# A change to a kernel

A Trainium2 kernel in raw Bass. Each change is traced through the code before it is run; then its result is given, and at the end why.

## The inputs

From the reference program:

~~~python
kernel_name = 'mk_xattn_ffn_d1_seqx_r2_80f759'
_drawn_inputs = setup_inputs
def setup_inputs(seed: int=0):
    np.random.seed(seed)
    _w = jnp.asarray
    def _rec_inputs():
        import jax
        import jax.numpy as jnp
        _rk = jax.random.key(seed)
        x = -0.000125 + 0.9999 * jax.random.normal(jax.random.fold_in(_rk, 1), (8, 100, 512), jnp.float32)
        _lenS = 100 - jax.random.randint(jax.random.fold_in(_rk, 7), (8,), 0, max(1, 100 // 4) + 1, jnp.int32)
        _lenS2 = 722 - jax.random.randint(jax.random.fold_in(_rk, 8), (8,), 0, max(1, 722 // 4) + 1, jnp.int32)
        _ctx_1024P = jax.random.normal(jax.random.fold_in(_rk, 11), (8, 16, 512), jnp.float32)
        _ctx_1024c = jax.random.dirichlet(jax.random.fold_in(_rk, 511), 0.3 * jnp.ones((16,), jnp.float32), (8, 722))
        _ctx_1024t = jnp.einsum('bsk,bkd->bsd', _ctx_1024c, _ctx_1024P)
        _ctx_1024t = _ctx_1024t * jax.lax.rsqrt(jnp.mean(jnp.square(_ctx_1024t)) + 1e-12) * 0.953939
        ctx_1024 = -1.78809e-06 + 0.0312453 * (_ctx_1024t + 0.3 * jax.random.normal(jax.random.fold_in(_rk, 611), (8, 722, 512), jnp.float32))
        return (x, ctx_1024)
    x, ctx_1024 = _rec_inputs()
    def _L0_xattn_setup():
        import jax, jax.numpy as jnp
        import numpy as np
        E, T, H, F = (16, 1024, 512, 2048)
        key = jax.random.key(seed)
        kx, k1, k2, k3 = jax.random.split(key, 4)
        s = 1.0 / np.sqrt(H)
        return {'x': jax.random.normal(kx, (E, T, H), dtype=jnp.float32), 'w1': jax.random.normal(k1, (E, F, H), dtype=jnp.float32) * s, 'v1': jax.random.normal(k2, (E, F, H), dtype=jnp.float32) * s, 'w2': jax.random.normal(k3, (E, F, H), dtype=jnp.float32) * s}
    _L0_xattn_all = _L0_xattn_setup()
    _L0_xattn_in = {k: v for k, v in _L0_xattn_all.items() if k in ()}
    del _L0_xattn_all
    def _L0_ffn_setup():
        import jax, jax.numpy as jnp
        import numpy as np
        B, S, D, F, E = (2, 1024, 512, 1024, 16)
        key = jax.random.key(seed)
        k = jax.random.split(key, 4)
        scale1 = float(np.sqrt(2.0 / D))
        scale2 = float(np.sqrt(2.0 / F))
        return {'h': jax.random.normal(k[0], (B, S, D), dtype=jnp.float32), 'router_w': jax.random.normal(k[1], (D, E), dtype=jnp.float32) * (1.0 / np.sqrt(D)), 'w1': jax.random.normal(k[2], (E, D, F), dtype=jnp.float32) * scale1, 'b1': jnp.zeros((E, F), dtype=jnp.float32), 'w2': jax.random.normal(k[3], (E, F, D), dtype=jnp.float32) * scale2, 'b2': jnp.zeros((E, D), dtype=jnp.float32)}
    _L0_ffn_all = _L0_ffn_setup()
    _L0_ffn_in = {k: v for k, v in _L0_ffn_all.items() if k in ('router_w', 'w1', 'b1', 'w2', 'b2')}
    del _L0_ffn_all
    return {'x': x, 'ctx_1024': ctx_1024, 'L0_ffn_router_w': _L0_ffn_in['router_w'], 'L0_ffn_w1': _L0_ffn_in['w1'], 'L0_ffn_b1': _L0_ffn_in['b1'], 'L0_ffn_w2': _L0_ffn_in['w2'], 'L0_ffn_b2': _L0_ffn_in['b2']}
def setup_inputs(seed=0):
    import zlib
    import numpy as np
    out = dict(_drawn_inputs(seed))
    spreads = {'L0_ffn_b1': (0.0, 0.416), 'L0_ffn_b2': (0.0, 0.407)}
    factors = {}
    for name, (base, spread) in spreads.items():
        noise = np.random.default_rng([zlib.crc32(name.encode()), seed]).standard_normal(out[name].shape)
        drawn = base * np.exp(spread * noise) if base else spread * noise
        out[name] = jnp.asarray(drawn.astype(out[name].dtype))
    for name, factor in factors.items():
        out[name] = (out[name] * factor).astype(out[name].dtype)
    return out
~~~

## The kernel

This version passes the check below. Parts that the changes do not touch are left out, as marked.

~~~python
from contextlib import ExitStack
import numpy as np
import concourse.bass as bass
from concourse import mybir
F32 = mybir.dt.float32
I32 = mybir.dt.int32
U32 = mybir.dt.uint32
ALU = mybir.AluOpType
ACT = mybir.ActivationFunctionType
AX = mybir.AxisListType
P = 128
NB, T, D, S = 8, 100, 512, 722
E, F = 16, 1024
TOK = NB * T
KD = D // P
KF = F // P
SC = -(-S // P)
CW = [min(P, S - P * c) for c in range(SC)]
XS, CS = 96, 80
SA = 3 * P
XR = 3
U = 32
Q = 4
ROW = P + 4
EARLY = 4
RING = 8
NT = TOK // U - 1
FIX = 5
EB = FIX + 1
NU = 48
MOST = E + (TOK - E) // U
KH = KF // 2
SLOTS = 5
PART = 3 * D
WL = KD * F
EPS = 1e-5
FAR = float(1 << 16)
C_ID, C_NH = 0, P
C_ONE = C_NH + 1
C_TRI = C_ONE + P
C_EM = C_TRI + T
C_HS = C_EM + E
C_OFF = C_HS + E
C_THR = C_OFF + E
C_NU = C_THR + NT + 1
C_TC = C_NU + NU
C_TW = C_TC + P
C_FAR = C_TW + NB
C_ALL = C_FAR + 1
def shape_constants():
    c = np.zeros((P, C_ALL), np.float32)
    p, e = np.arange(P), np.arange(E)
    c[:, C_ID:C_ID + P] = np.eye(P)
    c[:, C_NH] = -0.5
    c[:, C_ONE:C_ONE + P] = 1
    c[:, C_TRI:C_TRI + T] = p[:, None] < np.arange(T)
    c[:, C_EM:C_EM + E] = e - E
    c[:, C_OFF:C_OFF + E] = U * (e < EARLY)
    c[:, C_THR:C_THR + NT + 1] = U * np.arange(NT + 1)
    c[:, C_THR] = -1
    c[:, C_NU:C_NU + NU] = np.arange(NU)
    c[:, C_TC:C_TC + P] = p % U
    c[:, C_TW:C_TW + NB] = Q * (p[:, None] + T * np.arange(NB)) - FAR
    c[:, C_FAR] = FAR + p // U
    return c
def build(nc, x, ctx_main, ctx_rest, ctxT_a, ctxT_b, router, w1, b1, w2, b2, consts, out):
    rows = nc.dram_tensor("rows", (TOK, Q * ROW), F32).ap()
    rows_q = rows.rearrange("n (j c) -> (n j) c", c=ROW)
    b2_q = nc.dram_tensor("b2_q", (Q, E, P), F32).ap()
    out_q = out.rearrange("b t (j d) -> (b t j) d", j=Q)
    with ExitStack() as stack:
        def sb(name, shape, dt=F32):
            return stack.enter_context(nc.sbuf_tensor(name, shape, dt))
        def sem(name):
            return stack.enter_context(nc.semaphore(name))
        def sems(name, n):
            return [sem(f"{name}{i}") for i in range(n)]
        W_early = sb("W_early", [P, SLOTS - 1, 2 * WL])
        area = sb("area", [P, 6 * PART])
        first_area = sb("first_area", [P, XR * D + D + KD * E])
        con = sb("con", [P, C_ALL])
        b1s, b2s = sb("b1s", [P, E, KF]), sb("b2s", [P, E, P])
        rc = sb("rc", [P, KD, E])
        xnT = sb("xnT", [P, KD, T])
        hidT = sb("hidT", [P, SC, T])
        xw = sb("xw", [T, 2, Q, ROW])
        x2T = sb("x2T", [P, KD, T])
        grow = sb("grow", [P, RING, ROW])
        res = sb("res", [P, P])
        unit = sb("unit", [P, 3 * KF * U])
        tb, rb, xT, rT = (sb(n, [P, P]) for n in ("tb", "rb", "xT", "rT"))
        tab_e, lin = sb("tab_e", [P, EARLY], U32), sb("lin", [P, NU], U32)
        idx = [sb(f"idx{i}", [P, 1], U32) for i in range(Q)]
        at = [sb(f"at{i}", [P, 1], U32) for i in range(2)]
        ends, border = sb("ends", [P, E + 1], I32), sb("border", [P, 2 * SLOTS + E + 1], I32)
        bn_x, ag_x, ve_x, rs_x = sb("bn_x", [T, 6]), sb("ag_x", [T, 2]), sb("ve_x", [T, 1]), sb("rs_x", [T, 1])
        bn_t, ag_t, ve_t = sb("bn_t", [T, 6]), sb("ag_t", [T, 2]), sb("ve_t", [T, 1])
        top, cand, who = sb("top", [T, 1]), sb("cand", [T, E]), sb("who", [T, 1])
        zt, gate, blank = (sb(n, [T, 1]) for n in ("zt", "gate", "blank"))
        hot_all, rank_tmp, rank = sb("hot_all", [T, NB, E]), sb("rank_tmp", [T, E]), sb("rank", [T, 1])
        over_tmp, quot_all, rest_all = sb("over_tmp", [T, NT]), sb("quot_all", [T, NB]), sb("rest_all", [T, NB])
        w_e, e_hot = sb("w_e", [T, EB]), sb("e_hot", [T, EB, EARLY])
        is_e, s_all, w_all, u_all = (sb(n, [T, NB]) for n in ("is_e", "s_all", "w_all", "u_all"))
        pad_now = sb("pad_now", [P, EARLY])
        n2, units, cinc, base = sb("n2", [P, E]), sb("units", [P, E]), sb("cinc", [P, E]), sb("base", [P, E])
        xin = first_area[:, 0:XR * D].rearrange("p (r d) -> p r d", r=XR)
        xn_all = first_area[:, XR * D:XR * D + D]
        xn = xn_all[0:T]
        hb0 = [unit[:, KH * U * i:KH * U * i + KH * U] for i in range(2)]
        hb = [unit[:, KH * U * (2 + i):KH * U * (3 + i)] for i in range(2)]
        hT = unit[:, 4 * KH * U:6 * KH * U].rearrange("p (c t) -> p c t", c=KF)
        tok_e = unit[0:T, 0:EB * P].rearrange("p (b q) -> p b q", b=EB)
        y = first_area[:, D:D + Q * P]
        tok_all = first_area[0:T, XR * D - NB * P + D:XR * D + D].rearrange("p (b q) -> p b q", b=NB)
        over = first_area[:, 0:E * (NT + 1)].rearrange("p (e n) -> p e n", e=E)
        rw = first_area[:, XR * D + D:XR * D + D + KD * E].rearrange("p (k e) -> p k e", k=KD)
        W = [W_early[:, s] for s in range(SLOTS - 1)] + [area[:, 0:2 * WL]]
        W1 = [w[:, 0:WL].rearrange("p (k f) -> p k f", k=KD) for w in W]
        W2 = [w[:, WL:2 * WL].rearrange("p (c d) -> p c d", c=KF) for w in W]
        def ctxT_part(n):
            at0, w = PART * (n % 3), (SA, S - SA)[n % 2]
            return area[:, at0:at0 + KD * w].rearrange("p (k s) -> p k s", k=KD)
        def ctx_part(n):
            at0 = PART * (3 + n % 3)
            return area[:, at0:at0 + PART].rearrange("p (c d) -> p c d", c=3)
        plan_hid = hidT[:, :, :].rearrange("p c t -> p (c t)")
        u_hot = plan_hid[0:T, 0:NB * NU].rearrange("p (b n) -> p b n", b=NB)
        hot_base = plan_hid[0:T, NB * NU:NB * NU + NB * E].rearrange("p (b e) -> p b e", b=NB)
        ident, neg_half, ones = con[:, C_ID:C_ID + P], con[0:T, C_NH:C_NH + 1], con[:, C_ONE:C_ONE + P]
        tri, e_low = con[0:T, C_TRI:C_TRI + T], con[0:T, C_EM:C_EM + E]
        hot_sum = con[0:T, C_HS:C_HS + E]
        off, thr = con[:, C_OFF:C_OFF + E], con[:, C_THR:C_THR + NT + 1]
        u_row, t_row = con[0:T, C_NU:C_NU + NU], con[0:T, C_TC:C_TC + P]
        tok_w, far_col = con[0:T, C_TW:C_TW + NB], con[:, C_FAR:C_FAR + 1]
        bank = [stack.enter_context(nc.psum_tensor(f"bank{i}", [P, 512], F32)) for i in range(8)]
        p_xa, p_xb, p_att, p_t, p_two, p_lg, p_h, p_y = bank
        p_hh, p_r = (p_h[:, 0:P], p_two[:, 0:P]), p_xb[:, 320:320 + P]
        p_lin, p_e = p_lg[:, 256:256 + NU], p_two[:, 384:384 + EARLY]
        p_rk, p_cnt, p_rc = p_lg[:, 64:64 + E], p_lg[:, 128:128 + E], p_lg[:, 192:192 + E]
        s_con0, s_con, s_bias = sem("s_con0"), sem("s_con"), sem("s_bias")
        s_x, s_T, s_C = sems("s_x_in", XR), sems("s_T", 3), sems("s_C", 3)
        s_b2q, s_r = sem("s_b2q"), sem("s_r")
        s_w = [sems(f"s_w{i}_", 4) for i in range(SLOTS)]
        s_row, s_er = sems("s_row", 2), sems("s_er", EARLY)
        s_g, s_done = sems("s_g", RING), sems("s_done", 2)
        s_xnps, s_xps, s_x2ps, s_lgps, s_rkps = sem("s_xnps"), sems("s_xps", 2), sem("s_x2ps"), sem("s_lgps"), sem("s_rkps")
        s_att0, s_att, s_rcps, s_cnt = sem("s_att0"), sem("s_att"), sem("s_rcps"), sem("s_cnt")
        s_gelu, s_xnT, s_x2T, s_tanh = sems("s_gelu", 2), sem("s_xnT"), sem("s_x2T"), sem("s_tanh")
# ... lines 149 to 156 left out
        s_plan, s_ends, s_blank = sem("s_plan"), sem("s_ends"), sem("s_blank")
        s_tab_e, s_lin = sem("s_tab_e"), sem("s_lin")
        s_tb0, s_tb, s_xT, s_res = sem("s_tb0"), sem("s_tb"), sem("s_xT"), sem("s_res")
        s_h, s_hc, s_hb, s_act = sems("s_h", 2), sems("s_hc", 2), sems("s_hb", 2), sems("s_act", 2)
        s_y, s_yo, s_yfree, s_idx, s_at, s_rows = (sem(n) for n in ("s_y", "s_yo", "s_yfree", "s_idx", "s_at", "s_rows"))
        s_apart_p = sem("s_apart_p")
        block = stack.enter_context(nc.Block())
        def t_count(n):
            return 16 * (n // 3 + 1)
        def c_count(n):
            return sum(48 if m % 2 else 16 for m in range(n % 3, n + 1, 3))
        def rows_landed(eng, b):
            eng.wait_ge(s_row[0], 16 * (b // 2 + 1))
            if b > 0:
                eng.wait_ge(s_row[1], 16 * ((b + 1) // 2))
        def end_of(eng, e):
            return eng.value_load(ends[0:1, e:e + 1], min_val=e + 1, max_val=MOST - (E - 1 - e))
        def border_at(eng, n):
            return eng.value_load(border[0:1, bass.ds(n, 1)], min_val=1, max_val=MOST + EARLY + 1)
        @block.sync
        def _(sp):
            def load_x(b):
                sp.dma_start(xin[0:XS, b % XR, :], x[b][0:XS]).then_inc(s_x[b % XR], 16)
                if b == 0:
                    return
                load_x_rest(b)
            def load_x_rest(b):
                sp.dma_start(xin[XS:T, b % XR, :], x[b][XS:T]).then_inc(s_x[b % XR], 16)
            def load_ctxT(n):
                sp.dma_start(ctxT_part(n), (ctxT_a, ctxT_b)[n % 2][n // 2]).then_inc(s_T[n % 3], 16)
            def load_ctx(n):
                if n % 2 == 0:
                    sp.dma_start(ctx_part(n), ctx_main[n // 2][:, 0:3, :]).then_inc(s_C[n % 3], 16)
                else:
                    rest = ctx_rest[n // 2]
                    sp.dma_start(ctx_part(n)[:, 0:2, :], ctx_main[n // 2][:, 3:5, :]).then_inc(s_C[n % 3], 16)
                    sp.dma_start(ctx_part(n)[0:CS, 2, :], rest[0:CS]).then_inc(s_C[n % 3], 16)
                    sp.dma_start(ctx_part(n)[CS:CW[-1], 2, :], rest[CS:CW[-1]]).then_inc(s_C[n % 3], 16)
            def load_w(e, piece):
                w, src = (W1, w1) if piece < 2 else (W2, w2)
                n = (KD, KF)[piece // 2] // 2
                h = piece % 2
                sp.dma_start(w[e % SLOTS][:, n * h:n * h + n], src[e][:, n * h:n * h + n]
                             ).then_inc(s_w[e % SLOTS][piece], 16)
# ... lines 201 to 250 left out
            for e in range(SLOTS, E):
                end = end_of(sp, e - SLOTS)
                sp.wait_ge(s_h[1], sp.snap(end + EARLY))
                load_w(e, 0)
                load_w(e, 1)
                sp.wait_ge(s_y, sp.snap(end + (EARLY + 1)))
                load_w(e, 2)
                load_w(e, 3)
        @block.tensor
        def _(pe):
            def transpose_xn(b):
                pe.wait_ge(s_xn, b + 1)
                for k in range(KD):
                    last = nc.tensor.transpose(p_t[:, T * k:T * k + T], xn[:, P * k:P * k + P], ident[0:T, 0:T])
                last.then_inc(s_xnps, 1)
            def hidden(b, c):
                n = 2 * b + c // 3
                if c % 3 == 0:
                    pe.wait_ge(s_T[n % 3], t_count(n))
                bank_c = (p_xa, p_xb)[c // 3]
                at0 = T * (c % 3)
                for k in range(KD):
                    last = nc.tensor.matmul(bank_c[0:CW[c], at0:at0 + T],
                                            ctxT_part(n)[:, k, P * (c % 3):P * (c % 3) + CW[c]], xnT[:, k, :],
                                            start=(k == 0), stop=(k == KD - 1))
                if c % 3 == 2:
                    last.then_inc(s_xps[c // 3], 1)
            def attention(b, c):
                n = 2 * b + c // 3
                if c % 3 == 0:
                    pe.wait_ge(s_C[n % 3], c_count(n))
                    pe.wait_ge(s_hid[c // 3], b + 1)
                last = nc.tensor.matmul(p_att[0:T, :], hidT[0:CW[c], c, :], ctx_part(n)[0:CW[c], c % 3, :],
                                        start=(c == 0), stop=(c == SC - 1))
                if c == 2:
                    last.then_inc(s_att0, 1)
                if c == SC - 1:
                    last.then_inc(s_att, 1)
            def transpose_x2(b):
                pe.wait_ge(s_x2, b + 1)
                for j in range(Q):
                    last = nc.tensor.transpose(p_t[:, T * j:T * j + T], xw[:, b % 2, j, 0:P], ident[0:T, 0:T])
                last.then_inc(s_x2ps, 1)
            def logits(b):
                pe.wait_ge(s_x2T, b + 1)
                for k in range(KD):
                    last = nc.tensor.matmul(p_lg[0:T, 0:E], x2T[:, k, :], rc[:, k, :],
                                            start=(k == 0), stop=(k == KD - 1))
                last.then_inc(s_lgps, 1)
            def ranks(b):
                pe.wait_ge(s_hot, b + 1)
                pe.wait_ge(s_sum, b + (b > FIX))
                nc.tensor.matmul(p_rk[0:T, :], tri, hot_all[:, b, :], start=True, stop=False)
                nc.tensor.matmul(p_rk[0:T, :], ones[0:T, 0:T], hot_sum, start=False, stop=True).then_inc(s_rkps, 1)
            def early_slots():
                pe.wait_ge(s_eslot, 1)
                for b in range(EB):
                    last = nc.tensor.matmul(p_e, tok_e[:, b, :], e_hot[:, b, :], start=(b == 0), stop=(b == EB - 1))
                last.then_inc(s_eps, 1)
            def all_slots():
                pe.wait_ge(s_tok, NB)
                pe.wait_ge(s_u, 1)
                for b in range(NB):
                    last = nc.tensor.matmul(p_lin, tok_all[:, b, :], u_hot[:, b, :], start=(b == 0), stop=(b == NB - 1))
                last.then_inc(s_linps, 1)
            def counts(summed):
                pe.wait_ge(s_sum, summed)
                nc.tensor.matmul(p_cnt, ones[0:T, :], hot_sum, start=True, stop=True).then_inc(s_cnt, 1)
            def last_counts():
                pe.wait_ge(s_hot, NB)
                pe.wait_ge(s_sum, NB)
                nc.tensor.matmul(p_cnt, ones[0:T, :], hot_sum, start=True, stop=False)
                nc.tensor.matmul(p_cnt, ones[0:T, :], hot_all[:, NB - 1, :], start=False, stop=True).then_inc(s_cnt, 1)
            def weights_of(e):
                if isinstance(e, int):
                    return e % SLOTS, 16 * (e // SLOTS) + 16
                slot, turn = e
                return slot, turn
            def first_layer(v, e, half):
                slot, landed = weights_of(e)
                if half == 0:
                    pe.wait_ge(s_xT, v)
                for k in range(KD):
                    if half == 0 and k % 2 == 0:
                        pe.wait_ge(s_w[slot][k // 2], landed)
                    w = W1[slot][:, k, :].rearrange("p (c q l) -> p q c l", c=KF, q=Q)
                    for q in range(Q):
# ... lines 338 to 341 left out
            def residual(v):
                pe.wait_ge(s_res, v)
                for q in range(Q):
                    last = nc.tensor.matmul(p_r[U * q:U * q + U, :], rT[:, U * q:U * q + U], ident,
                                            start=True, stop=True, tile_position=(0, U * q))
                last.then_inc(s_r, 1)
            def second_layer(v, e):
                second_half(v, e, 0)
                second_half(v, e, 1)
            def second_half(v, e, half):
                slot, landed = weights_of(e)
                if half == 0:
                    pe.wait_ge(s_yo, v)
                for c in range(KH * half, KH * half + KH):
                    if c % KH == 0:
                        pe.wait_ge(s_act[c // KH], v)
                        pe.wait_ge(s_w[slot][2 + c // KH], landed)
                    for q in range(Q):
                        last = nc.tensor.matmul(p_y[U * q:U * q + U, 0:P], hT[:, c, :],
# ... lines 361 to 366 left out
            for b in range(NB):
                pe.wait_ge(s_xnT, b + 1)
                if b == 0:
                    pe.wait_ge(s_zero, 1)
                else:
                    pe.wait_ge(s_hid[0], b)
                hidden(b, 0)
# ... lines 374 to 379 left out
                if b > 0:
                    logits(b - 1)
                    pe.wait_ge(s_hid[1], b)
                else:
                    pe.wait_ge(s_con, 16 + 16 * KD)
                    for k in range(KD):
# ... lines 386 to 407 left out
            def unit_of(e, v):
                first_layer(v, e, 0)
                first_layer(v, e, 1)
                residual(v)
                second_layer(v, e)
            def body(first, k):
                begin = border_at(pe, pe.snap(first + k))
                end = border_at(pe, pe.snap(first + (k + 1)))
                turn = pe.snap((first // SLOTS * 4 + SLOTS) // SLOTS * 16)
                with pe.Fori(begin, end) as v:
                    unit_of((k, turn), v)
            with pe.Fori(0, SLOTS + E, SLOTS) as first:
                body(first, 0)
                with pe.If(first < E):
                    pe.wait_ge(s_ends, 1)
                    body(first, 1)
                    with pe.If(first < 1):
                        all_slots()
                    body(first, 2)
                    body(first, 3)
                    with pe.If(first > 0):
                        body(first, SLOTS - 1)
        @block.scalar
        def _(act):
            def copy_rows(dst, src, wait, signal, b):
                act.wait_ge(wait, b + 1)
                nc.scalar.copy(dst[:, :, :], src[:, 0:KD * T].rearrange("p (k t) -> p k t", k=KD)).then_inc(signal, 1)
            def gelu_part(b, part):
                act.wait_ge(s_xps[part], b + 1)
                if b > 0:
                    act.wait_ge(s_att, b)
                nc.scalar.activation(hidT[:, 3 * part:3 * part + 3, :],
                                     (p_xa, p_xb)[part][:, 0:3 * T].rearrange("p (c t) -> p c t", c=3),
                                     ACT.Gelu_apprx_tanh).then_inc(s_gelu[part], 1)
            def gate_tanh(b):
                act.wait_ge(s_z, b + 1)
                nc.scalar.activation(gate[:, :], zt[:, :], ACT.Tanh, scale=0.5).then_inc(s_tanh, 1)
            def gelu_unit(v, half):
                act.wait_ge(s_hb[half], v)
                nc.scalar.activation(hT[:, KH * half:KH * half + KH, :],
                                     hb[half].rearrange("p (c t) -> p c t", c=KH), ACT.Gelu).then_inc(s_act[half], 1)
# ... lines 449 to 463 left out
            gelu_unit(1, 1)
            for j in range(1, EARLY):
                gelu_unit(j + 1, 0)
                gelu_unit(j + 1, 1)
            act.wait_ge(s_ends, 1)
            past = act.value_load(border[0:1, SLOTS + E:SLOTS + E + 1], min_val=E + EARLY + 1, max_val=MOST + EARLY + 1)
            with act.Fori(EARLY + 1, past) as v:
                gelu_unit(v, 0)
                gelu_unit(v, 1)
        @block.vector
        def _(dve):
            def x_stats(b):
                src = xin[0:T, b % XR, :]
                dve.wait_ge(s_x[b % XR], 32 * (b // XR) + 32)
                nc.vector.bn_stats(bn_x[:, :], src).then_inc(s_bnx, 1)
                dve.wait_ge(s_bnx, b + 1)
                nc.vector.bn_aggr(ag_x[:, :], bn_x[:, :]).then_inc(s_agx, 1)
                dve.wait_ge(s_agx, b + 1)
                nc.vector.tensor_scalar(ve_x[:, :], ag_x[:, 1:2], EPS, None, ALU.add).then_inc(s_vex, 1)
            def x_norm(b):
                dve.wait_ge(s_rsx, b + 1)
                if b > 0:
                    dve.wait_ge(s_xnps, b)
                nc.vector.tensor_scalar(xn, xin[0:T, b % XR, :], ag_x[:, 0:1], rs_x[:, 0:1], ALU.subtract, ALU.mult
                                        ).then_inc(s_xn, 1)
            def add_x2(b):
                dve.wait_ge(s_att, b + 1)
                if b > 1:
                    dve.wait_ge(s_row[b % 2], 16 * (b // 2))
                nc.vector.tensor_tensor(xw[:, b % 2, :, 0:P].rearrange("p g (k r) -> p g k r", k=KD),
                                        xin[0:T, b % XR, :].rearrange("p (k g r) -> p g k r", k=KD, g=Q),
                                        p_att[0:T, :].rearrange("p (k g r) -> p g k r", k=KD, g=Q), ALU.add
                                        ).then_inc(s_x2, 1)
            def x2_stats(b):
                dve.wait_ge(s_x2, b + 1)
                nc.vector.bn_stats(bn_t[:, :], xw[:, b % 2, :, 0:P]).then_inc(s_bnt, 1)
                dve.wait_ge(s_bnt, b + 1)
                nc.vector.bn_aggr(ag_t[:, :], bn_t[:, :]).then_inc(s_agt, 1)
                dve.wait_ge(s_agt, b + 1)
                nc.vector.tensor_scalar(ve_t[:, :], ag_t[:, 1:2], EPS, None, ALU.add).then_inc(s_vet, 1)
                nc.vector.tensor_copy(xw[:, b % 2, :, P + 1:P + 2], ag_t[:, 0:1].unsqueeze(1).to_broadcast([T, Q, 1]))
            def multiply(b, part):
                dve.wait_ge(s_gelu[part], b + 1)
                here = hidT[:, 3 * part:3 * part + 3, :]
                nc.vector.tensor_tensor(here, here, (p_xa, p_xb)[part][:, 0:3 * T].rearrange("p (c t) -> p c t", c=3),
                                        ALU.mult).then_inc(s_hid[part], 1)
            def route(b):
                dve.wait_ge(s_lgps, b + 1)
                nc.vector.tensor_reduce(top[:, :], p_lg[0:T, 0:E], AX.X, ALU.max).then_inc(s_top, 1)
                dve.wait_ge(s_top, b + 1)
                nc.vector.scalar_tensor_tensor(out=cand[:, :], in0=p_lg[0:T, 0:E], scalar=top[:, 0:1], in1=e_low,
                                               op0=ALU.is_ge, op1=ALU.mult).then_inc(s_cand, 1)
                dve.wait_ge(s_cand, b + 1)
                nc.vector.tensor_reduce(who[:, :], cand[:, :], AX.X, ALU.min).then_inc(s_who, 1)
                dve.wait_ge(s_who, b + 1)
                nc.vector.tensor_scalar(hot_all[:, b, :], e_low, who[:, 0:1], None, ALU.is_equal).then_inc(s_hot, 1)
                dve.wait_ge(s_rst, b + 1)
                nc.vector.tensor_tensor(zt[:, :], top[:, :], xw[:, b % 2, 0, P + 2:P + 3], ALU.mult).then_inc(s_z, 1)
            def place_rows(b):
                dve.wait_ge(s_rkps, b + 1)
                nc.vector.tensor_tensor_reduce(rank_tmp[:, :], p_rk[0:T, :], hot_all[:, b, :], 1.0, 0.0,
                                               ALU.mult, ALU.add, rank[:, :]).then_inc(s_rank, 1)
                if b + 1 < NB:
                    nc.vector.tensor_tensor(hot_sum, hot_sum, hot_all[:, b, :], ALU.add).then_inc(s_sum, 1)
                dve.wait_ge(s_rank, b + 1)
                nc.vector.tensor_scalar(over_tmp[:, :], thr[0:T, 1:NT + 1], rank[:, 0:1], None, ALU.is_le
                                        ).then_inc(s_over, 1)
                dve.wait_ge(s_over, b + 1)
                nc.vector.tensor_reduce(quot_all[:, b:b + 1], over_tmp[:, :], AX.X, ALU.add).then_inc(s_quot, 1)
                dve.wait_ge(s_quot, b + 1)
                nc.vector.tensor_scalar(rest_all[:, b:b + 1], quot_all[:, b:b + 1], -float(U), rank[:, 0:1],
                                        ALU.mult, ALU.add).then_inc(s_rest, 1)
            def write_gate(b):
                dve.wait_ge(s_tanh, b + 1)
                nc.vector.tensor_scalar(xw[:, b % 2, :, P + 3:P + 4], gate[:, 0:1].unsqueeze(1).to_broadcast([T, Q, 1]),
                                        0.5, 0.5, ALU.mult, ALU.add).then_inc(s_gate, 1)
            def fix_early():
                dve.wait_ge(s_cnt, 1)
                nc.vector.tensor_scalar(pad_now[:, :], p_cnt[:, 0:EARLY], float(U), -1.0, ALU.min, ALU.mult
                                        ).then_inc(s_plan, 1)
                dve.wait_ge(s_plan, 1)
                nc.vector.scalar_tensor_tensor(out=hot_sum[0:1, 0:EARLY], in0=pad_now[0:1, :], scalar=float(U),
                                               in1=hot_sum[0:1, 0:EARLY], op0=ALU.add, op1=ALU.add).then_inc(s_sum, 1)
            def early_tokens():
                dve.wait_ge(s_rest, EB)
                nc.vector.scalar_tensor_tensor(out=w_e[:, :], in0=quot_all[:, 0:EB], scalar=0.0, in1=tok_w[:, 0:EB],
                                               op0=ALU.is_equal, op1=ALU.mult).then_inc(s_we, 1)
                nc.vector.tensor_tensor(tok_e, t_row.unsqueeze(1).to_broadcast([T, EB, P]),
                                        rest_all[:, 0:EB].unsqueeze(2).to_broadcast([T, EB, P]), ALU.is_equal)
                dve.wait_ge(s_we, 1)
                nc.vector.tensor_tensor(e_hot[:, :, :], hot_all[:, 0:EB, 0:EARLY],
                                        w_e[:, :].unsqueeze(2).to_broadcast([T, EB, EARLY]), ALU.mult
                                        ).then_inc(s_eslot, 1)
            def early_table():
                dve.wait_ge(s_eps, 1)
                nc.vector.tensor_scalar(tab_e[:, :], p_e, far_col, None, ALU.add).then_inc(s_tab_e, 1)
            def plan_ends():
                dve.wait_ge(s_cnt, 2)
                nc.vector.tensor_tensor(n2[:, :], p_cnt, off, ALU.subtract).then_inc(s_plan, 1)
                dve.wait_ge(s_plan, 2)
                nc.vector.tensor_tensor(over, n2[:, :].unsqueeze(2).to_broadcast([P, E, NT + 1]),
                                        thr.unsqueeze(1).to_broadcast([P, E, NT + 1]), ALU.is_gt).then_inc(s_plan, 1)
                dve.wait_ge(s_plan, 3)
                nc.vector.tensor_reduce(units[:, :], over, AX.X, ALU.add).then_inc(s_plan, 1)
                dve.wait_ge(s_plan, 4)
                nc.vector.tensor_tensor_scan(cinc[:, :], ones[:, 0:E], units[:, :], 0.0, ALU.mult, ALU.add
                                             ).then_inc(s_plan, 1)
                dve.wait_ge(s_plan, 5)
                nc.vector.tensor_scalar(border[:, SLOTS + 1:SLOTS + 1 + E], cinc[:, :], float(EARLY + 1), None, ALU.add
                                        ).then_inc(s_ends, 1)
                nc.vector.tensor_copy(ends[:, 0:E], cinc[:, :]).then_inc(s_ends, 1)
                nc.vector.tensor_scalar(ends[:, E:E + 1], cinc[:, E - 1:E], -float(RING), None, ALU.add).then_inc(s_ends, 1)
                nc.vector.tensor_tensor(base[:, :], cinc[:, :], units[:, :], ALU.subtract).then_inc(s_plan, 1)
            def token_weights(b0, n, done):
                to = slice(b0, b0 + n)
                dve.wait_ge(s_rest, b0 + n)
                nc.vector.tensor_reduce(is_e[:, to], hot_all[:, to, 0:EARLY], AX.X, ALU.add).then_inc(s_weight, 1)
                dve.wait_ge(s_weight, done + 1)
                nc.vector.tensor_tensor(s_all[:, to], quot_all[:, to], is_e[:, to], ALU.subtract).then_inc(s_weight, 1)
                dve.wait_ge(s_weight, done + 2)
                nc.vector.scalar_tensor_tensor(out=w_all[:, to], in0=s_all[:, to], scalar=0.0, in1=tok_w[:, to],
                                               op0=ALU.is_ge, op1=ALU.mult).then_inc(s_weight, 1)
                dve.wait_ge(s_weight, done + 3)
                for b in range(b0, b0 + n):
                    nc.vector.tensor_scalar(tok_all[:, b, :], t_row, rest_all[:, b:b + 1], w_all[:, b:b + 1],
                                            ALU.is_equal, ALU.mult).then_inc(s_tok, 1)
            def plan_units():
                dve.wait_ge(s_plan, 6)
                nc.vector.tensor_tensor(hot_base, hot_all[:, :, :], base[0:T, :].unsqueeze(1).to_broadcast([T, NB, E]),
                                        ALU.mult).then_inc(s_plan, 1)
                dve.wait_ge(s_plan, 7)
                nc.vector.tensor_reduce(u_all[:, :], hot_base, AX.X, ALU.add).then_inc(s_plan, 1)
                dve.wait_ge(s_plan, 8)
                nc.vector.tensor_tensor(u_all[:, :], u_all[:, :], s_all[:, :], ALU.add).then_inc(s_plan, 1)
                dve.wait_ge(s_plan, 9)
                nc.vector.tensor_tensor(u_hot, u_row.unsqueeze(1).to_broadcast([T, NB, NU]),
                                        u_all[:, :].unsqueeze(2).to_broadcast([T, NB, NU]), ALU.is_equal
                                        ).then_inc(s_u, 1)
            def unit_table():
                dve.wait_ge(s_linps, 1)
                nc.vector.tensor_scalar(lin[:, :], p_lin, far_col, None, ALU.add).then_inc(s_lin, 1)
            def of(x):
                return x if isinstance(x, int) else dve.snap(x)
            def row_of(j):
                at0 = of(j % RING) * ROW
                flat = grow[:, :, :].rearrange("p r c -> p (r c)")
                return lambda lo, n: flat[:, bass.ds(at0 + lo, n)]
            def fetch(j, signal):
                row = row_of(j)
                nc.vector.tensor_scalar(tb[:, :], row(0, P), row(P + 1, 1), row(P + 2, 1), ALU.subtract, ALU.mult)
                nc.vector.tensor_copy(rb[:, :], row(0, P)).then_inc(signal, 1)
            def turn_tokens(signal, v):
                dve.wait_ge(signal, v)
                nc.vector.transpose(xT[:, :], tb[:, :]).then_inc(s_xT, 1)
            def b1_of(e):
                if isinstance(e, int):
                    return b1s[:, e, :]
                return b1s[:, :, :].rearrange("p e c -> p (e c)")[:, bass.ds(dve.snap(e * KF), KF)]
            def b2_of(e):
                if isinstance(e, int):
                    return b2s[:, e, :]
                return b2s[:, :, :].rearrange("p e c -> p (e c)")[:, bass.ds(dve.snap(e * P), P)]
            def hidden(v, e, half):
                dve.wait_ge(s_h[half], v)
                nc.vector.transpose(hb0[half], p_hh[half]).then_inc(s_hc[half], 1)
                dve.wait_ge(s_hc[half], v)
                nc.vector.tensor_tensor(hb[half].rearrange("p (n t) -> p n t", n=KH),
                                        hb0[half].rearrange("p (n t) -> p n t", n=KH),
                                        b1_of(e).rearrange("p (n h) -> p h n", h=2)[:, half, :].unsqueeze(2
                                                           ).to_broadcast([P, KH, U]), ALU.add).then_inc(s_hb[half], 1)
            def residual(j, v, e):
                dve.wait_ge(s_r, v)
                nc.vector.transpose(rT[:, :], rb[:, :])
                nc.vector.scalar_tensor_tensor(out=res[:, :], in0=b2_of(e), scalar=row_of(j)(P + 3, 1), in1=p_r,
                                               op0=ALU.mult, op1=ALU.add).then_inc(s_res, 1)
            def finish(j, v):
                dve.wait_ge(s_y, v)
                dve.wait_ge(s_yfree, v)
                dve.wait_ge(s_res, v)
                to = of(j % Q) * P
                nc.vector.scalar_tensor_tensor(out=y[:, bass.ds(to, P)], in0=p_y[:, 0:P], scalar=row_of(j)(P + 3, 1),
                                               in1=res[:, :], op0=ALU.mult, op1=ALU.add).then_inc(s_yo, 1)
            dve.sem_inc(s_yo, 1)
            dve.sem_inc(s_y, 1)
            nc.vector.memset(p_xb[U * 2:P, 2 * T:3 * T], 0.0).then_inc(s_zero, 1)
            nc.vector.memset(xw[:, :, :, P:P + 1], 0.0)
            nc.vector.memset(blank[:, :], 0.0)
            for n in range(SLOTS + 1):
                nc.vector.memset(border[:, n:n + 1], min(n, EARLY) + 1)
            nc.vector.memset(first_area[3 * U:P, 0:XR * D + D], 0.0).then_inc(s_zero, 1)
            dve.wait_ge(s_zero, 2)
            x_stats(0)
            x_norm(0)
            dve.wait_ge(s_rcps, 1)
            nc.vector.scalar_tensor_tensor(out=rc[:, :, :], in0=p_rc.unsqueeze(1).to_broadcast([P, KD, E]),
                                           scalar=-1.0 / D, in1=rw, op0=ALU.mult, op1=ALU.add).then_inc(s_rc, 1)
            dve.wait_ge(s_con, 16 + 16 * KD)
            for b in range(NB):
# ... lines 662 to 708 left out
            fetch(2, s_tb)
            turn_tokens(s_tb, 2)
            residual(1, 2, 1)
            finish(1, 3)
            unit_table()
            dve.wait_ge(s_er[3], 16)
            dve.wait_ge(s_xT, 3)
            fetch(3, s_tb)
            hidden(3, 2, 0)
            hidden(3, 2, 1)
            turn_tokens(s_tb, 3)
            residual(2, 3, 2)
            finish(2, 4)
            hidden(4, 3, 0)
            hidden(4, 3, 1)
            dve.wait_ge(s_g[0], 16)
            fetch(4, s_tb)
            turn_tokens(s_tb, 4)
            residual(3, 4, 3)
            dve.wait_ge(s_ends, 1)
            with dve.Fori(0, E) as e:
                begin = border_at(dve, dve.snap(e + SLOTS))
                end = border_at(dve, dve.snap(e + (SLOTS + 1)))
                with dve.Fori(begin, end) as v:
                    finish(v + (RING - 2), v)
                    hidden(v, e, 0)
                    hidden(v, e, 1)
                    dve.wait_ge(s_rows, v)
                    fetch(v, s_tb)
                    turn_tokens(s_tb, v)
                    residual(v + (RING - 1), v, e)
            past = border_at(dve, SLOTS + E)
            finish(past + (RING - 2), past)
        @block.gpsimd
        def _(pool):
            def inverse_root(b, ve, dst, n, s_ve, s_rs):
                pool.wait_ge(s_ve, b + 1)
                nc.gpsimd.tensor_tensor(dst, ve[:, 0:1].to_broadcast([T, n]), neg_half.to_broadcast([T, n]), ALU.pow
                                        ).then_inc(s_rs, 1)
            def put_rows(b):
                pool.wait_ge(s_gate, b + 1)
                nc.gpsimd.dma_start(rows[T * b:T * b + T, :], xw[:, b % 2, :, :].rearrange("p j c -> p (j c)")
                                    ).then_inc(s_row[b % 2], 16)
            def number(x):
                return x if isinstance(x, int) else pool.snap(x)
            def put_out(j, r, index):
                nc.gpsimd.indirect_dma_start(out_q, bass.IndirectOffsetOnAxis(ap=index, axis=0),
                                             y[:, P * r:P * r + P], None,
                                             bounds_check=bound_piece, oob_is_err=False).then_inc(s_done[r % 2], 16)
                if not isinstance(j, int) or j > 0:
                    pool.wait_ge(s_done[1 - r % 2], number(8 * j + 8 * (r % 2)))
                pool.sem_inc(s_yfree, 1)
            def gather(r, index):
                nc.gpsimd.indirect_dma_start(grow[:, (r + EARLY) % RING, :], None, rows_q,
                                             bass.IndirectOffsetOnAxis(ap=index, axis=0),
                                             bounds_check=bound_piece, oob_is_err=False).then_inc(s_g[r], 16)
            def landed(i, r):
                pool.wait_ge(s_g[r], number(2 * i + (16 - 2 * r)))
                pool.sem_inc(s_rows, 1)
            def step(i, r, ahead=True):
                nc.gpsimd.tensor_copy(at[r % 2][:, :], lin[:, bass.ds(i, 1)]).then_inc(s_at, 1)
                if ahead:
                    nc.gpsimd.tensor_copy(idx[r % Q][:, :], lin[:, bass.ds(pool.snap(i + RING), 1)]).then_inc(s_idx, 1)
                pool.wait_ge(s_at, pool.snap(i + 1))
                pool.wait_ge(s_yo, pool.snap(i + (EARLY + 2)))
                pool.sem_inc(s_apart_p, 1)
                put_out(i + EARLY, r % Q, at[r % 2][:, :])
                if ahead:
                    pool.wait_ge(s_idx, pool.snap(i + 1))
                    pool.sem_inc(s_apart_p, 1)
                    gather(r, idx[r % Q][:, :])
            pool.sem_inc(s_yfree, 4)
            pool.sem_inc(s_rows, 3)
            bound_early, bound_piece = pool.to_reg(Q * T * (NB - 1) - 1), pool.to_reg(Q * TOK - 1)
            nc.gpsimd.memset(grow[:, :, :], 0.0).then_inc(s_blank, 1)
            pool.wait_ge(s_con0, 16)
            inverse_root(0, ve_x, rs_x[:, :], 1, s_vex, s_rsx)
            for b in range(NB):
                if b > 0:
                    inverse_root(b - 1, ve_t, xw[:, (b - 1) % 2, :, P + 2], Q, s_vet, s_rst)
                if b + 1 < NB:
                    inverse_root(b + 1, ve_x, rs_x[:, :], 1, s_vex, s_rsx)
                if b == FIX + 2:
                    rows_landed(pool, FIX)
                    pool.wait_ge(s_tab_e, 1)
                    pool.wait_ge(s_blank, 1)
                    for e in range(EARLY):
                        nc.gpsimd.indirect_dma_start(grow[:, e, :], None, rows_q[0:Q * T * EB],
                                                     bass.IndirectOffsetOnAxis(ap=tab_e[:, e:e + 1], axis=0),
                                                     bounds_check=bound_early, oob_is_err=False).then_inc(s_er[e], 16)
                if b > 0:
                    put_rows(b - 1)
            inverse_root(NB - 1, ve_t, xw[:, (NB - 1) % 2, :, P + 2], Q, s_vet, s_rst)
            put_rows(NB - 1)
            pool.wait_ge(s_yo, 2)
            put_out(0, 0, tab_e[:, 0:1])
            pool.wait_ge(s_yo, 3)
            put_out(1, 1, tab_e[:, 1:2])
            rows_landed(pool, NB - 1)
            pool.wait_ge(s_lin, 1)
            for i in range(Q):
                gather(i, lin[:, i:i + 1])
            pool.wait_ge(s_yo, EARLY)
            put_out(2, 2, tab_e[:, 2:3])
            for i in range(2):
                landed(i, i)
                gather(Q + i, lin[:, Q + i:Q + i + 1])
            pool.wait_ge(s_yo, EARLY + 1)
            put_out(3, 3, tab_e[:, 3:4])
            for i in range(2, EARLY):
                landed(i, i)
                gather(Q + i, lin[:, Q + i:Q + i + 1])
            landed(Q, Q)
            pool.wait_ge(s_ends, 3)
            ahead = pool.value_load(ends[0:1, E:E + 1], min_val=E - RING, max_val=MOST - RING)
            left = pool.snap(ahead % RING)
            whole = pool.snap(ahead // RING * RING)
            def tail(n):
                for r in range(n):
                    step(whole + r, r)
                    landed(whole + (r + RING - 3), (r + RING - 3) % RING)
                for r in range(n, n + RING):
                    step(whole + r, r % RING, False)
                    if r + RING - 3 < n + RING:
                        landed(whole + (r + RING - 3), (r + RING - 3) % RING)
                    else:
                        pool.sem_inc(s_rows, 1)
            with pool.Fori(0, whole, RING) as i:
                for r in range(RING):
                    step(i + r, r)
                    landed(i + (r + RING - 3), (r + RING - 3) % RING)
            for n in range(RING):
                with pool.If(left == n):
                    tail(n)
            for r in range(2):
                done = pool.snap(ahead + (1 - r))
                pool.wait_ge(s_done[r], pool.snap(done // 2 * 16 + 8 * (RING + EARLY)))
            for r in range(RING):
                landings = pool.snap(ahead + (2 * RING - 1 - r))
                pool.wait_ge(s_g[r], pool.snap(landings // RING * 16))
            pool.sem_inc(s_apart_p, 1)
def kernel(x, ctx_1024, L0_ffn_router_w, L0_ffn_w1, L0_ffn_b1, L0_ffn_w2, L0_ffn_b2):
    import concourse.bacc as bacc
    from concourse.bass_utils import run_bass_kernel_spmd
    def laid(a, shape, order):
        return np.ascontiguousarray(np.transpose(np.reshape(np.asarray(a), shape), order))
    ctx = np.asarray(ctx_1024)
    full = P * (SC - 1)
    arrays = {
        "x": np.ascontiguousarray(x),
        "ctx_main": laid(ctx[:, 0:full], (NB, SC - 1, P, D), (0, 2, 1, 3)),
        "ctx_rest": np.ascontiguousarray(ctx[:, full:S]),
        "ctxT_a": laid(ctx[:, 0:SA], (NB, SA, KD, P), (0, 3, 2, 1)),
        "ctxT_b": laid(ctx[:, SA:S], (NB, S - SA, KD, P), (0, 3, 2, 1)),
        "router": laid(L0_ffn_router_w, (KD, P, E), (1, 0, 2)),
        "w1": laid(L0_ffn_w1, (E, KD, P, F), (0, 2, 1, 3)),
        "b1": laid(L0_ffn_b1, (E, 2, 4, P), (3, 0, 2, 1)).reshape(P, E, KF),
        "w2": laid(L0_ffn_w2, (E, KF, P, D), (0, 2, 1, 3)),
        "b2": np.ascontiguousarray(L0_ffn_b2),
        "consts": shape_constants(),
    }
    nc = bacc.Bacc("TRN2", target_bir_lowering=False, num_devices=1)
    args = [nc.dram_tensor(f"in_{n}", a.shape, mybir.dt.from_np(a.dtype), kind="ExternalInput").ap()
            for n, a in arrays.items()]
    out = nc.dram_tensor("out", (NB, T, D), F32, kind="ExternalOutput").ap()
    build(nc, *args, out)
    r = run_bass_kernel_spmd(nc, [{f"in_{n}": a for n, a in arrays.items()}], core_ids=[0])
    return r.results[0]["out"]
~~~

## The check

Each version is built for the chip and then run in the instruction-level simulator with its race detector on. The run must end, and the outputs must be finite and agree with the reference within bounds. A version can fail by a data race, a semaphore race, a deadlock, NaN or inf, wrong values, a read of memory that it has not written, or a refusal by the build. The simulator fills memory that was never written with NaN and refuses most reads of bytes that still belong to an earlier tile.

## Change 1, to the kernel above

~~~diff
--- before.py
+++ after.py
@@ -89,7 +89,7 @@
         res = sb("res", [P, P])
         unit = sb("unit", [P, 3 * KF * U])
         tb, rb, xT, rT = (sb(n, [P, P]) for n in ("tb", "rb", "xT", "rT"))
-        tab_e, lin = sb("tab_e", [P, EARLY], U32), sb("lin", [P, NU], U32)
+        tab_e, lin = sb("tab_e", [P, EARLY], U32), sb("lin", [P, NU + RING], U32)
         idx = [sb(f"idx{i}", [P, 1], U32) for i in range(Q)]
         at = [sb(f"at{i}", [P, 1], U32) for i in range(2)]
         ends, border = sb("ends", [P, E + 1], I32), sb("border", [P, 2 * SLOTS + E + 1], I32)
@@ -601,7 +601,7 @@
                                         ).then_inc(s_u, 1)
             def unit_table():
                 dve.wait_ge(s_linps, 1)
-                nc.vector.tensor_scalar(lin[:, :], p_lin, far_col, None, ALU.add).then_inc(s_lin, 1)
+                nc.vector.tensor_scalar(lin[:, 0:NU], p_lin, far_col, None, ALU.add).then_inc(s_lin, 1)
             def of(x):
                 return x if isinstance(x, int) else dve.snap(x)
             def row_of(j):
@@ -762,21 +762,26 @@
                 nc.gpsimd.indirect_dma_start(grow[:, (r + EARLY) % RING, :], None, rows_q,
                                              bass.IndirectOffsetOnAxis(ap=index, axis=0),
                                              bounds_check=bound_piece, oob_is_err=False).then_inc(s_g[r], 16)
+            def arrived(i, r):
+                pool.wait_ge(s_g[r], number(2 * i + (16 - 2 * r)))
             def landed(i, r):
-                pool.wait_ge(s_g[r], number(2 * i + (16 - 2 * r)))
+                arrived(i, r)
                 pool.sem_inc(s_rows, 1)
-            def step(i, r, ahead=True):
+            def step(i, r, ahead, behind):
                 nc.gpsimd.tensor_copy(at[r % 2][:, :], lin[:, bass.ds(i, 1)]).then_inc(s_at, 1)
-                if ahead:
-                    nc.gpsimd.tensor_copy(idx[r % Q][:, :], lin[:, bass.ds(pool.snap(i + RING), 1)]).then_inc(s_idx, 1)
+                nc.gpsimd.tensor_copy(idx[r % Q][:, :], lin[:, bass.ds(pool.snap(i + RING), 1)]).then_inc(s_idx, 1)
                 pool.wait_ge(s_at, pool.snap(i + 1))
                 pool.wait_ge(s_yo, pool.snap(i + (EARLY + 2)))
                 pool.sem_inc(s_apart_p, 1)
                 put_out(i + EARLY, r % Q, at[r % 2][:, :])
-                if ahead:
-                    pool.wait_ge(s_idx, pool.snap(i + 1))
+                pool.wait_ge(s_idx, pool.snap(i + 1))
+                pool.sem_inc(s_apart_p, 1)
+                with pool.If(i < ahead):
+                    gather(r, idx[r % Q][:, :])
+                with pool.If(i < behind):
+                    arrived(i + (RING - 3), (r + RING - 3) % RING)
                     pool.sem_inc(s_apart_p, 1)
-                    gather(r, idx[r % Q][:, :])
+                pool.sem_inc(s_rows, 1)
             pool.sem_inc(s_yfree, 4)
             pool.sem_inc(s_rows, 3)
             bound_early, bound_piece = pool.to_reg(Q * T * (NB - 1) - 1), pool.to_reg(Q * TOK - 1)
@@ -821,25 +826,19 @@
             landed(Q, Q)
             pool.wait_ge(s_ends, 3)
             ahead = pool.value_load(ends[0:1, E:E + 1], min_val=E - RING, max_val=MOST - RING)
-            left = pool.snap(ahead % RING)
-            whole = pool.snap(ahead // RING * RING)
-            def tail(n):
-                for r in range(n):
-                    step(whole + r, r)
-                    landed(whole + (r + RING - 3), (r + RING - 3) % RING)
-                for r in range(n, n + RING):
-                    step(whole + r, r % RING, False)
-                    if r + RING - 3 < n + RING:
-                        landed(whole + (r + RING - 3), (r + RING - 3) % RING)
-                    else:
-                        pool.sem_inc(s_rows, 1)
+            total = pool.snap(ahead + RING)
+            behind = pool.snap(ahead + 3)
+            whole = pool.snap(total // RING * RING)
+            left = pool.snap(total % RING)
+            def rest(r):
+                with pool.If(left > r):
+                    step(pool.snap(whole + r), r, ahead, behind)
+                    if r + 2 < RING:
+                        rest(r + 1)
             with pool.Fori(0, whole, RING) as i:
                 for r in range(RING):
-                    step(i + r, r)
-                    landed(i + (r + RING - 3), (r + RING - 3) % RING)
-            for n in range(RING):
-                with pool.If(left == n):
-                    tail(n)
+                    step(pool.snap(i + r), r, ahead, behind)
+            rest(0)
             for r in range(2):
                 done = pool.snap(ahead + (1 - r))
                 pool.wait_ge(s_done[r], pool.snap(done // 2 * 16 + 8 * (RING + EARLY)))
~~~

### Trace

1. Hunks in order.
 - Hunk 1: `lin` grows from `[P, NU]` to `[P, NU + RING]`, 48 to 56 columns of U32.
 - Hunk 2: `unit_table` writes `lin[:, 0:NU]` only.
 - Hunk 3: `arrived` is split out of `landed`. `step` takes `ahead, behind`, always copies into `idx[r % Q]` and waits on `s_idx`. It puts the gather under `If(i < ahead)` and the `s_g` wait under `If(i < behind)`, and always increments `s_rows`. `s_apart_p` gets further increments.
 - Hunk 4: `tail` goes. `total`, `behind`, a new `whole` and `left`, and a recursive `rest(r)` come in.

2. Space. In bytes per partition: `W_early` 131072, `area` 36864, `first_area` 8448, `con` 615*4 = 2460, `b1s` 512, `b2s` 8192, `rc` 256, `xnT` 1600, `hidT` 2400, `xw` 4224, `x2T` 1600, `grow` 4224, `res` 512, `unit` 3072, four [P,P] tiles 2048. That comes to 207484. The small tensors, `lin` at 224 included, add 1860, so the sum is 209344. The Trainium skill gives about 208 KiB usable. The margin is about 3,500, and rounding some 60 tensors up to 32 bytes costs less than 2 KiB. It fits.

3. Operand of hunk 2. `p_lin` is [P, 48] of PSUM and the output is [P, 48] at unit step in a 56-column row of SBUF. VectorE may read PSUM and write SBUF, and the shapes agree. Columns 48 to 55 are never written. Does anything read them?

4. Columns read. Let n be the unit count. `MOST = 16 + 784 // 32` = 40, and the loaded `ahead` is n - 8, between 8 and 32. Steps run i = 0 .. total-1 with `total = ahead + RING` = n. The largest `idx` read is `lin[i + RING]` at i = n-1, which is column n+7, at most 47. The largest `at` read is column n-1, at most 39. Both lie inside the 48 written, and `pool.wait_ge(s_lin, 1)` precedes the loop.

5. Static bound of the dynamic slice. `whole` is at most 40. If the builder takes the loop variable up to 40, i + 7 + 8 = 55, which is column 55 of 56. In `rest`, 40 + 6 + 8 = 54. With the old 48 columns this bound would fail; 56 covers it.

6. Number of steps. With n = 29: ahead = 21, total = 29, whole = 24, left = 5. The loop gives steps 0..23. `rest(0)` runs while left > r, so r = 0..4 gives steps 24..28. The old code had whole = 16, left = 5 and `tail(5)`: r = 0..12, steps 16..28. The sets agree. With left = 7, `rest(5)` tests 5 + 2 < 8 and calls `rest(6)`, which runs step whole+6 and stops at 8 < 8. With left = 0 (n = 40), nothing follows step 39. `whole` is a multiple of 8, so r equals i % 8 everywhere.

7. Gathers. The old code gathered for i < ahead. The new `If(i < ahead)` issues them for 0..20 at n = 29, each fetching unit i+8, the last being 28. `ahead` is at least 8, so the first trip always gathers.

8. Landings. The old tail called `landed` for `r + RING - 3 < n + RING`, that is r < n+3, and otherwise incremented `s_rows` alone. In absolute terms that is i < ahead + 3 = `behind`. The value waited for at i = 0 is `s_g[5] >= 2*5 + 16 - 10` = 16, the first gather into that ring place. At i = 3 it is r = 0: 2*8 + 16 = 32, met by the initial `gather(0)` plus step 0's. At i = 23, n = 29: unit 28, place 4, 56 + 16 - 8 = 64. The gathers of place 4 are units 4, 12, 20, 28, four times 16 = 64. It is reachable. At i = 24 the branch is skipped; without it the wait would be for unit 29, never gathered. `s_rows` rises once per step in both versions, after the wait.

9. Does the separated `s_rows` increment lose the order with the landing? The wait on `s_g[...]` is followed by `pool.sem_inc(s_apart_p, 1)` inside the `If`, then `pool.sem_inc(s_rows, 1)` in the same Pool stream. A waiting instruction holds the stream, so the `s_rows` increment follows. DVE's `dve.wait_ge(s_rows, v)` before `fetch` therefore still covers `grow`. The `s_apart_p` increment also means no wait is left as the last thing in a block.

10. Overwriting `idx[r % Q]`, the riskiest reuse, since an indirect DMA may still be reading it. Step i overwrites what the gather of step i-4 (unit i+4) uses. Step i-1 called `arrived(i - 1 + 5)`, unit i+4, exactly. It ran if i-1 < ahead + 3, which is i-4 < ahead, the same condition under which the gather was issued. At n = 29 the last gather is step 20. Step 24 overwrites `idx[0]` and step 23 (23 < 24) waited for it. Steps 25..28 overwrite indices of steps 21..24, which had no gather and whose copies were waited for through `s_idx`. No unordered pair appears.

11. `s_idx`. It rises once each step and the wait is `i + 1`. At step 28 the count is 29 and the wait 29. Previously both stopped at ahead; now both continue. Each wait can only be met by all copies so far. The same count holds for `s_at`, whose lines are unchanged.

12. `put_out`. `j = i + EARLY` with r % Q. The wait for `s_done[1 - r % 2]` is `8j + 8(r % 2)`: at i = 0, 32 on `s_done[1]`, met by outputs 1 and 3. It is unchanged, and `at[r % 2]` keeps its protection: step i+1 waits for step i's output before step i+2 copies. The final waits on `s_done` and `s_g` use `ahead`, whose value is unchanged: place 4 at n = 29 needs (21 + 11)//8*16 = 64, as in step 8.

13. Could the new branches hang? `gather` still sits after the `s_yo >= i + 6` wait and before the landing wait, as the old order had it. DVE's `finish` for unit v needs `s_yfree`, raised in `put_out` every step, and `s_rows`, raised every step. No new wait on another engine was added.

14. Build. `If(i < ahead)` compares two register values, where printed code compares a value with a constant (`first < E`, `left == n`). The Trainium skill does not say anything on this. All of `i`, `ahead`, `behind`, `whole`, `left` are snapped or loaded, and `Fori(begin, end)` already takes register bounds. Nesting goes seven deep, each level keeping few live values. Enclosing blocks dominate the nested ones, so no register is used where its computation was skipped. This residue cannot be closed by a printed line.

15. Omitted lines (parts of `first_layer`, `second_half` and the prologues) are on other engines and untouched by the change.

16. Weighing. No fault was found in counts, columns, order or space. The riskiest new access is the unconditional copy into `idx[r % Q]` near the end, closed by `If(i < behind)` with `arrived(i + (RING - 3), ...)` one step earlier. What remains is builder risk from register-against-register comparison and deep nesting. The forecast is that the rewritten loop does the same work as the old one and passes.

Verdict before the run: it passes the check (chance of passing: 87 in 100).

### Result

The version passed the check. It also gave the right result on a Trainium2 chip.

## Why change 1 passed

A near version deadlocked:

~~~text
DeadlockException: Deadlock detected!
simulate(): machine quiescent with 5 timeline(s) still parked — deadlock:
  Core 0: PL waits for DVE, DVE waits for PL.
  The program has branches, so an instruction said to be still to come may never run.
  Core 0: PL is stuck at I-2939 (EventSemaphore, just before kernel.py:755): s_yo (Sem215) is 32 and must be >= 33. DVE I-2215 (TensorScalarPtr, kernel.py:644) adds 1 on each pass of its loop, and DVE is stuck in that loop at I-3225; 1 more instruction would add to it.
[cut]
~~~

From that version to this one:

~~~diff
--- before.py
+++ after.py
@@ -763,6 +763,8 @@
                                              bass.IndirectOffsetOnAxis(ap=index, axis=0),
                                              bounds_check=bound_piece, oob_is_err=False).then_inc(s_g[r], 16)
+            def arrived(i, r):
+                pool.wait_ge(s_g[r], number(2 * i + (16 - 2 * r)))
             def landed(i, r):
-                pool.wait_ge(s_g[r], number(2 * i + (16 - 2 * r)))
+                arrived(i, r)
                 pool.sem_inc(s_rows, 1)
             def step(i, r, ahead, behind):
@@ -778,5 +780,7 @@
                     gather(r, idx[r % Q][:, :])
                 with pool.If(i < behind):
-                    landed(i + (RING - 3), (r + RING - 3) % RING)
+                    arrived(i + (RING - 3), (r + RING - 3) % RING)
+                    pool.sem_inc(s_apart_p, 1)
+                pool.sem_inc(s_rows, 1)
             pool.sem_inc(s_yfree, 4)
             pool.sem_inc(s_rows, 3)
~~~

The easiest break is the end of the output loop, where gathers have stopped but DVE still waits for `s_rows`. DVE's last trips run `dve.wait_ge(s_rows, v)` up to v = n + 4, n being the unit count. Pool holds 8 counts before the loop: `pool.sem_inc(s_rows, 3)` and five `landed` calls. The unconditional `pool.sem_inc(s_rows, 1)` at the end of `step` makes 8 + i before step i, against i + 5 needed to release its `s_yo` wait for i + 6.

In the near version `landed`, with its increment, sat inside `If(i < behind)`. The count then stopped at 8 + (n - 5) = n + 3, one short of n + 4. The message fits n = 28: Pool's last step, i = 27, waits for `s_yo` 33. `s_yo` is 32 after `finish` at v = 32. DVE then likely waits for `s_rows` 32 with 31 given; the message does not name that semaphore. The one remaining increment is the last `finish`, after the loop. The rule comes from the code's counts: the landing wait may be conditional, but the increments must still reach the n + 4 that DVE waits for. The replaced `tail` met it with its `else: pool.sem_inc(s_rows, 1)`.

The trace in hindsight. The forecast was right. Step 8 decided it: it found `s_rows` raised once per step, with the landing wait only for i < `behind`; step 13 applied this to a hang.
Step 13 is false in "`finish` for unit v needs `s_yfree`, raised in `put_out` every step, and `s_rows`": `finish` waits on `s_y`, `s_yfree` and `s_res`; the `s_rows` wait stands before `fetch` in the loop.
Step 14 is false in "Nesting goes seven deep": `rest(0)` to `rest(6)` give seven, and the `If` inside `step` makes eight.
The build doubt of step 14, register against register and deep nesting, is settled by the pass. Step 5's bound rested on a guess about the builder; whether 48 columns would fail is not run.

To carry over. When a Pool loop's tail is folded into conditionals, count each semaphore increment another engine waits on through the last trip, and check that steps that skip the guarded wait still give the increment.
